# A change to a kernel

A Trainium2 kernel in raw Bass. Each change is traced through the code before it is run; then its result is given, and at the end why.

## The inputs

From the reference program:

~~~python
kernel_name = 'mk_adj_preln_d4_adj_r2_d3ea9e'
~~~

The reference program's inputs, by name, type and shape:

~~~text
x: float32 [8, 1024, 256]
adj: float32 [8, 1024, 1024]
L0_gnn_Wq_w: float32 [256, 256]
L0_gnn_Wq_b: float32 [256]
L0_gnn_Wk_w: float32 [256, 256]
L0_gnn_Wk_b: float32 [256]
L0_gnn_Wv_w: float32 [256, 256]
L0_gnn_Wv_b: float32 [256]
L1_gnn_w: float32 [256, 256]
L2_gnn_W: float32 [256, 512]
L3_gnn_Wv: float32 [256, 256]
L3_gnn_bv: float32 [256]
L3_gnn_aw: float32 [512, 1]
L3_gnn_ab: float32 [1]
L3_gnn_Wk: float32 [3, 256, 256]
L3_gnn_bk: float32 [3, 256]
~~~

## The kernel

This version passes the check below.

~~~python
from contextlib import ExitStack
import concourse.bass as bass
from concourse import mybir
F32 = mybir.dt.float32
F32R = mybir.dt.float32r
ALU = mybir.AluOpType
ACT = mybir.ActivationFunctionType
P = 128
B, N, D = 8, 1024, 256
NB = N // P
FB = D // P
CH = 512
BPC = CH // P
NT = NB * (N // CH)
NV = NT // 2
RW = D + 2
ACCS = 4
S_BANK = 4
HRING = 3
R3_RING = 3
RING = 3
LN_EPS, DEG_EPS, SUM_EPS = 1e-5, 1e-6, 1e-12
LNS = 4 * NB
RES = 5 * NB
ENDS = {0: BPC, BPC: BPC + 1, BPC + 1: NB}
DEN = NB + len(ENDS)
RDEN = 2 * len(ENDS) + 1
L0, L1, L2, L3A, L3B = (NB * k for k in range(5))
BLOCKS_PE = "O4 T0 O5 T1 J0 O6 T2 J1 T3 J2 O7 T4 J3 T5 J4 F0 T6 J5 F1 T7 J6 F2 J7 F3 F4 F5 F6 F7"
BLOCKS_ACT = "N0 H0 N1 N2 H1 R0 N3 H2 R1 N4 H3 R2 N5 H4 R3 N6 H5 R4 H6 R5 N7 H7 R6 R7"
BLOCKS_DVE = ("X0 S0 X1 S1 X2 S2 H0 X3 S3 H1 X4 S4 R0 H2 R1 X5 S5 H3 X6 S6 R2 H4 R3 X7 S7 H5 R4 H6 R5 "
              "H7 R6 R7 Q0")
WEIGHTS_PE = ("O4 T0 O5 T1 J0 O6 T2 J1 I0 T3 J2 T4 I1 O7 J3 I2 T5 I3 G0 J4 G1 T6 J5 I4 T7 J6 G2 I5 J7 "
              "G3 I6 G4 I7 G5 V0 G6 V1 V2 V3 G7 V4 V5 V6 V7")
WEIGHTS_ACT = ("N0 H0 N1 N2 H1 R0 N3 H2 R1 N4 H3 R2 N5 H4 R3 N6 C0 N7 H5 G0 R4 H6 E0 H7 G1 R5 R6 E1 W0 "
               "G2 R7 E2 C1 W1 G3 G4 E3 W2 G5 E4 W3 E5 W4 G6 E6 W5 G7 E7 W6 W7 K0 K1 K2 K3")
WEIGHTS_DVE = ("X0 S0 X1 S1 X2 S2 H0 X3 S3 H1 X4 S4 R0 H2 R1 X5 S5 H3 X6 S6 R2 H4 X7 S7 R3 L0 H5 R4 H6 "
               "L1 H7 P0 R5 R6 L2 P1 R7 L3 P2 L4 P3 L5 P4 L6 P5 L7 P6 D0 Y0 Y1 Y2 Y3 P7")
WEIGHTS_POOL = ("N0 N1 N2 N3 R0 N4 R1 N5 R2 N6 R3 N7 R4 R5 W0 R6 R7 W1 W2 W3 W4 W5 W6 W7 S0 S1 S2 S3 S4 "
                "K4 K5 K6 K7 S5 S6 S7 B0 B1")
TAIL_PE = "E0 E1 T4 E2 T5 E3 J4 T6 J5 T7 F4 J6 F5 J7 F6 F7"
TAIL_ACT = "N4 N5 H4 N6 H5 N7 R4 H6 R5 H7 R6 R7"
TAIL_DVE = "X4 S4 X5 X6 S5 X7 S6 S7 H4 H5 R4 H6 R5 H7 R6 R7"
FIRST_ACT = "N0 N1 N2 H0 H1 N3 H2 N4 H3 N5 H4 N6 H5 N7 H6 H7"
LAST_PE = "T0 T1 E0 E1 E2 T2 E3 T3 F4 T4 F5 T5 F6 T6 F7 T7 O4 t0 t1 O5 t2 O6 t3 O7"
LAST_ACT = "N0 N1 N2 H0 H1 K4 K5 K6 K7 N3 H2 N4 H3 N5 H4 N6 H5 N7 H6 H7 t0 t1 t2 t3"
LAST_DVE = ("S0 S1 S2 K0 K1 K2 K3 S3 S4 D4 Y4 D5 Y5 H0 Y6 Y7 H1 S5 H2 S6 H3 S7 H4 H5 H6 X0 H7 X1 X2 "
            "X3 X4 t0 t1 X5 t2 X6 t3 X7")
def gnn_program(nc, x_d, adjT_d, Wq_d, Wk_d, bq_d, bk_d, WvT_d, bv_d, w1_d, w2_d,
                wv3T_d, bv3_d, aw_d, ab_d, wk2_d, wk10_d, bk3_d, out_d):
    ctx = ExitStack()
    with ctx:
        def sb(name, shape, dt=F32):
            return ctx.enter_context(nc.sbuf_tensor(name, shape, dt))
        def sem(name):
            return ctx.enter_context(nc.semaphore(name))
        KB = 1024
        base = -(-nc.sbuf_base // 32) * 32
        sb("slab", [P, 108 * KB // 4])
        def at(name, shape, dt, off):
            return nc.alloc_sbuf_tensor_at(name, shape, dt, offset=base + off)
        a_hi = at("a_hi", [P, NB, N], F32R, 0)
        a_lo = at("a_lo", [P, NB, N], F32R, 32 * KB)
        a_work = at("a_work", [P, NB, N], F32, 32 * KB)
        t_hi = at("t_hi", [P, FB, N], F32R, 64 * KB)
        t_lo = at("t_lo", [P, FB, N], F32R, 72 * KB)
        terms = at("terms", [P, 7, BPC, D], F32, 64 * KB)
        G1, OWN = 0, 5
        si = at("si", [P, N], F32, 72 * KB)
        si2 = at("si2", [P, N], F32, 76 * KB)
        r3 = at("r3", [P, R3_RING, D + 2], F32, 80 * KB)
        p_hi = at("p_hi", [P, RING, CH], F32R, 80 * KB)
        p_lo = at("p_lo", [P, RING, CH], F32R, 86 * KB)
        p_work = at("p_work", [P, RING, CH], F32, 86 * KB)
        ht_hi = at("ht_hi", [P, FB, N], F32R, 92 * KB)
        ht_lo = at("ht_lo", [P, FB, N], F32R, 100 * KB)
        wq_raw = at("wq_raw", [P, FB, D], F32, 0)
        wk_raw = at("wk_raw", [P, FB, D], F32, 2 * KB)
        wv_raw = at("wv_raw", [P, FB, D], F32, 32 * KB)
        w1_raw = at("w1_raw", [P, FB, D], F32, 34 * KB)
        wv3_raw = at("wv3_raw", [P, FB, D], F32, 8 * KB)
        wk2_raw = at("wk2_raw", [P, FB, D], F32, 36 * KB)
        w2_raw = at("w2_raw", [P, FB, 2 * D], F32, 38 * KB)
        wk10_raw = at("wk10_raw", [P, FB, 2 * D], F32, 42 * KB)
        bk3_raw = at("bk3_raw", [P, 3, D], F32, 46 * KB)
        bq_raw = at("bq_raw", [P, FB], F32, 23 * KB)
        bk_raw = at("bk_raw", [P, FB], F32, 23 * KB + 32)
        bv3_raw = at("bv3_raw", [P, FB], F32, 23 * KB + 64)
        aw_raw = at("aw_raw", [P, 2, FB], F32, 23 * KB + 96)
        ab_raw = at("ab_raw", [P, 1], F32, 23 * KB + 128)
        bb = at("bb", [P, 2, FB], F32, 23 * KB + 160)
        aws = at("aws", [P, FB], F32, 23 * KB + 192)
        ones = at("ones", [P, P], F32, 24 * KB)
        sums = at("sums", [P, 2], F32, 25 * KB)
        bk_two = at("bk_two", [P, D], F32, 49 * KB)
        x_in = sb("x_in", [P, NB, D])
        x = sb("x", [P, NB, D])
        r_hi = [sb(f"r{k}_hi", [P, NB, RW], F32R) for k in range(2)]
        r_lo = [sb(f"r{k}_lo", [P, NB, RW], F32R) for k in range(2)]
        adj_in = sb("adj_in", [P, 2, 2, CH])
        wm = [sb(f"wm_{s}", [P, FB, D], F32R) for s in ("hi", "lo")]
        wv = [sb(f"wv_{s}", [P, FB, RW], F32R) for s in ("hi", "lo")]
        w1 = [sb(f"w1_{s}", [P, FB, D], F32R) for s in ("hi", "lo")]
        w2 = [sb(f"w2_{s}", [P, FB, 2 * D], F32R) for s in ("hi", "lo")]
        wk2 = [sb(f"wk2_{s}", [P, FB, RW], F32R) for s in ("hi", "lo")]
        wk10 = [sb(f"wk10_{s}", [P, FB, 2 * D], F32R) for s in ("hi", "lo")]
        bv_row = sb("bv_row", [P, D])
        bk_row = sb("bk_row", [P, D])
        h = sb("h", [P, HRING, D])
        u = sb("u", [P, 2, D])
        ident = sb("ident", [P, P])
        bn = sb("bn", [P, NB, 6])
        mv = sb("mv", [P, NB, 2])
        ve = sb("ve", [P, NB])
        rstd = sb("rstd", [P, NB])
        nmr = sb("nmr", [P, NB])
        minus_half = sb("minus_half", [P, 1])
        tc = sb("tc", [P, FB])
        g0 = sb("g0", [P, 1])
        s0 = sb("s0", [P, 1])
        g = sb("g", [P, NB])
        sj8 = sb("sj8", [P, NB])
        sj2 = sb("sj2", [P, NB])
        den = sb("den", [P, NB])
        rden = sb("rden", [P, NB])
        ps = ctx.enter_context(nc.psum_tensor("ps", [P, 8, CH], F32))
        passed_sp, passed_v, passed_p = sem("passed_sp"), sem("passed_v"), sem("passed_p")
        w_loaded, w_more_loaded = sem("w_loaded"), sem("w_more_loaded")
        x_loaded, stored = sem("x_loaded"), sem("stored")
        adj_loaded = [sem("adj_loaded0"), sem("adj_loaded1")]
        setup_v, setup_p, setup_a, setup_pe = sem("setup_v"), sem("setup_p"), sem("setup_a"), sem("setup_pe")
        bn_done, mv_done = sem("bn_done"), sem("mv_done")
        ve_done, rstd_done, nmr_done = sem("ve_done"), sem("rstd_done"), sem("nmr_done")
        xb_done = sem("xb_done")
        h_done, hthi_done = sem("h_done"), sem("hthi_done")
        tr_done = sem("tr_done")
        htlo_done = sem("htlo_done")
        pj_done, rhi_done, rlo_done = sem("pj_done"), sem("rhi_done"), sem("rlo_done")
        tp_done, thi_done, tlo_done = sem("tp_done"), sem("thi_done"), sem("tlo_done")
        s_done, exp_done, mul_done = sem("s_done"), sem("exp_done"), sem("mul_done")
        phi_done, plo_done, pv_done = sem("phi_done"), sem("plo_done"), sem("pv_done")
        ahi_done, alo_done = sem("ahi_done"), sem("alo_done")
        res_done, res_read = sem("res_done"), sem("res_read")
        den_done, rden_done, x2_done, out_done = sem("den_done"), sem("rden_done"), sem("x2_done"), sem("out_done")
        si_done, si_read = sem("si_done"), sem("si_read")
        leaky_done, e3_done = sem("leaky_done"), sem("e3_done")
        mul3_done, whi_done, wlo_done = sem("mul3_done"), sem("whi_done"), sem("wlo_done")
        r3_done, sj_done = sem("r3_done"), sem("sj_done")
        gh_done, g1_done, own_done = sem("gh_done"), sem("g1_done"), sem("own_done")
        ghi_done, glo_done, glo_late_done = sem("ghi_done"), sem("glo_done"), sem("glo_late_done")
        SETUP_BB = 2 + 2 + 1 + 3
        SETUP_T = SETUP_BB + (2 + 1 + 2) * FB
        SETUP_V = SETUP_T + 2 * FB + 4
        SETUP_P = 3 + 5 + 2
        WEIGHTS = ((wv, wv_raw), (w1, w1_raw), (w2, w2_raw), (wk2, wk2_raw), (wk10, wk10_raw))
        R_OF = {L0: 0, L1: 1, L2: 0, L3A: 1, L3B: 0}
        N_W, N_W_MORE = 8, 7
        def tr_bank(l, j):
            return 7 if j % 2 == 0 or (l == 1 and j < BPC) else 5
        def pj_bank(l, j):
            if l == 0:
                return (6, 7)[j % 2]
            return 6 if j % 2 == 0 or (l == 1 and j < BPC) else 4
        def last_use(bank, l, j):
            q = l * NB + j
            return next((p + 1 for p in range(q - 1, -1, -1) if bank(*divmod(p, NB)) == bank(l, j)), 0)
        T_BANKS = (7, 5, 7, 5)
        SI_BANKS = (0, 1)
        GH_BANKS = (2, 3, 7, 6, 5, 4, 7, 6)
        NEXT = 4
        def term(which, j):
            return terms[:, which + j // BPC, j % BPC]
        def bank_of(k):
            return slice(k.start % ACCS, k.start % ACCS + k.stop - k.start)
        def blk(j):
            return slice(j * P, (j + 1) * P)
        def pair(v):
            c, m = v // (NB // 2), v % (NB // 2) * 2
            return slice(m, m + 2), chunk(c)
        def chunk(c):
            return slice(c * CH, (c + 1) * CH)
        block = ctx.enter_context(nc.Block())
        @block.sync
        def _(sp):
            def halves(w):
                return w.rearrange("(a p) n -> p a n", p=P)
            def load_x(i):
                sp.dma_start(x_in[:], x_d[bass.ds(i, 1)].rearrange("b (j p) d -> p (b j) d", p=P)
                             if not isinstance(i, int) else
                             x_d[i].rearrange("(j p) d -> p j d", p=P)).then_inc(x_loaded, 16)
            def load_adj(i, s):
                c, pair_of = s % 8 // 4, s % 4
                src = adjT_d[i] if isinstance(i, int) else adjT_d[bass.ds(i, 1)]
                if isinstance(i, int):
                    src = src.rearrange("(a m p) n -> a p m n", m=2, p=P)[pair_of][:, :, chunk(c)]
                else:
                    src = src.rearrange("b (a m p) n -> a p (b m) n", m=2, p=P)[pair_of][:, :, chunk(c)]
                sp.dma_start(adj_in[:, s % 2], src).then_inc(adj_loaded[s % 2], 16)
            def freed(i, s):
                if s <= 9:
                    sp.wait_ge(mul_done, i * NT + 2 * (s - 1))
                    sp.sem_inc(passed_sp, 1)
                    sp.wait_ge(alo_done, i * NV + s - 1)
                else:
                    sp.wait_ge(mul3_done, i * NV + s - 9)
                sp.sem_inc(passed_sp, 1)
            def graph(i, more):
                for s in range(2, 8):
                    freed(i, s)
                    load_adj(i, s)
                sp.wait_ge(res_read, i * RES + L1)
                sp.sem_inc(passed_sp, 1)
                load_x(i + 1 if more else i)
                for s in range(8, 16):
                    freed(i, s)
                    load_adj(i, s)
                if more:
                    for s in range(16, 18):
                        freed(i, s)
                        load_adj(i + 1, s - 16)
            for dst, src in (
                (wk_raw[:], halves(Wk_d)), (wq_raw[:], halves(Wq_d)), (bq_raw[:], bq_d), (bk_raw[:], bk_d),
                (wv3_raw[:], halves(wv3T_d)), (bv3_raw[:], bv3_d), (aw_raw[:], aw_d),
                (ab_raw[:], ab_d.partition_broadcast(P)),
            ):
                sp.dma_start(dst, src).then_inc(w_loaded, 16)
            load_x(0)
            for k, (dst, src) in enumerate((
                (wv_raw[:], halves(WvT_d)), (bv_row[:], bv_d.partition_broadcast(P)),
                (w1_raw[:], halves(w1_d)), (w2_raw[:], halves(w2_d)), (wk2_raw[:], halves(wk2_d)),
                (wk10_raw[:], halves(wk10_d)), (bk3_raw[:], bk3_d.partition_broadcast(P)),
            )):
                sp.dma_start(dst, src).then_inc(w_more_loaded, 16)
                if k == 1:
                    for s in range(2):
                        load_adj(0, s)
            with sp.Fori(0, B - 1) as i:
                graph(i, True)
            graph(B - 1, False)
        @block.gpsimd
        def _(pool):
            gp = nc.gpsimd
            gp.memset(ident[:], 0.0).then_inc(setup_p, 1)
            gp.memset(minus_half[:], -0.5).then_inc(setup_p, 1)
            pool.wait_ge(setup_p, 2)
            gp.affine_select(out=ident[:], in_=ident[:], compare_op=ALU.not_equal, fill=1.0, base=0,
                             pattern=[[-1, P]], channel_multiplier=1).then_inc(setup_p, 1)
            def rstds(i, l, j):
                q = l * NB + j + 1
                pool.wait_ge(mv_done, i * LNS + q)
                pool.sem_inc(passed_p, 1)
                gp.tensor_scalar(ve[:, j:j + 1], mv[:, j, 1:2], LN_EPS, 1.0, ALU.add, ALU.mult).then_inc(ve_done, 1)
                pool.wait_ge(ve_done, i * LNS + q)
                gp.tensor_tensor(rstd[:, j:j + 1], ve[:, j:j + 1], minus_half[:], ALU.pow).then_inc(rstd_done, 1)
                pool.wait_ge(rstd_done, i * LNS + q)
                pool.sem_inc(passed_p, 1)
                gp.tensor_scalar(nmr[:, j:j + 1], mv[:, j, 0:1], rstd[:, j:j + 1], -1.0,
                                 ALU.mult, ALU.mult).then_inc(nmr_done, 1)
            def split_adj(i, v):
                mb, n = pair(v)
                pool.wait_ge(ahi_done, i * NV + v + 1)
                gp.tensor_tensor(a_lo[:, mb, n], adj_in[:, v % 2], a_hi[:, mb, n].bitcast(F32),
                                 ALU.subtract).then_inc(alo_done, 1)
            def w_split(i, v):
                mb, n = pair(v)
                pool.wait_ge(whi_done, i * NV + v + 1)
                gp.tensor_tensor(a_lo[:, mb, n], a_work[:, mb, n], a_hi[:, mb, n].bitcast(F32),
                                 ALU.subtract).then_inc(wlo_done, 1)
            def split_r(i, j):
                pool.wait_ge(rhi_done, i * LNS + 3 * NB + j + 1)
                gp.tensor_tensor(r_lo[1][:, j, 0:D], r3[:, j % R3_RING, 0:D], r_hi[1][:, j, 0:D].bitcast(F32),
                                 ALU.subtract).then_inc(rlo_done, 1)
            def own3(i, c):
                pool.wait_ge(g1_done, i * NB + (c + 1) * BPC)
                gp.tensor_tensor(terms[:, OWN + c], terms[:, OWN + c],
                                 bk_row[:].unsqueeze(1).broadcast_to([P, BPC, D]), ALU.add).then_inc(own_done, 1)
            def split_g(i, j):
                pool.wait_ge(ghi_done, i * NB + j + 1)
                gp.tensor_tensor(r_lo[0][:, j, 0:D], term(G1, j), r_hi[0][:, j, 0:D].bitcast(F32),
                                 ALU.subtract).then_inc(glo_late_done, 1)
            for j in range(NB):
                rstds(0, 0, j)
            steps = [3]
            def link(ins):
                steps[0] += 1
                ins.then_inc(setup_p, 1)
                pool.wait_ge(setup_p, steps[0])
            pool.wait_ge(w_more_loaded, 16 * N_W_MORE)
            for k, ((hi, lo), raw) in enumerate(WEIGHTS):
                width = raw.shape[2]
                pool.wait_ge(setup_a, k + 1)
                link(gp.tensor_tensor(lo[:, :, 0:width], raw[:], hi[:, :, 0:width].bitcast(F32), ALU.subtract))
            link(gp.tensor_tensor(bk_two[:], bk3_raw[:, 0], bk3_raw[:, 1], ALU.add))
            link(gp.tensor_tensor(bk_row[:], bk_two[:], bk3_raw[:, 2], ALU.add))
            assert steps[0] == SETUP_P
            with pool.Fori(0, B) as i:
                for v in range(NV):
                    split_adj(i, v)
                    for j in range(2 * v, min(2 * v + 2, NB)):
                        pool.wait_ge(h_done, i * LNS + j + 1)
                        gp.tensor_tensor(x_in[:, j], x_in[:, j], bv_row[:], ALU.add).then_inc(xb_done, 1)
                    for j in {4: (0, 1, 2), 5: (3,)}.get(v, ()):
                        rstds(i, 1, j)
                for j in range(BPC, NB):
                    rstds(i, 1, j)
                for j in range(NB):
                    rstds(i, 2, j)
                for what, j in WEIGHTS_POOL.split():
                    if what == "S":
                        rstds(i, NEXT, int(j))
                    else:
                        {"N": lambda i, j: rstds(i, 3, j), "R": split_r, "W": w_split, "B": own3,
                         "K": split_g}[what](i, int(j))
        @block.scalar
        def _(act):
            sc = nc.scalar
            def norm(i, l, j):
                q = l * NB + j + 1
                act.wait_ge(nmr_done, i * LNS + q)
                if q > HRING:
                    act.wait_ge(tr_done, i * LNS + q - HRING)
                src = x_in if l in (0, NEXT) else x
                sc.activation(h[:, (q - 1) % HRING], src[:, j], ACT.Relu, bias=nmr[:, j:j + 1],
                              scale=rstd[:, j:j + 1]).then_inc(h_done, 1)
            def ht(i, l, j):
                act.wait_ge(tr_done, i * LNS + l * NB + j + 1)
                sc.copy(ht_hi[:, :, blk(j)],
                        ps[:, tr_bank(l, j), 0:D].rearrange("p (a n) -> p a n", a=FB)).then_inc(hthi_done, 1)
            def right(i, l, j):
                k = l % 2
                act.wait_ge(pj_done, i * LNS + l * NB + j + 1)
                if l == 2:
                    sc.copy(term(OWN, j), ps[:, pj_bank(l, j), D:2 * D])
                if l == 3:
                    if j >= R3_RING:
                        act.wait_ge(rlo_done, i * LNS + l * NB + j - R3_RING + 1)
                        act.wait_ge(sj_done, i * NB + j - R3_RING + 1)
                        act.wait_ge(si_done, i * NB + j - R3_RING + 1)
                    sc.copy(r3[:, j % R3_RING], ps[:, pj_bank(l, j), 0:D + 2]).then_inc(r3_done, 1)
                sc.copy(r_hi[k][:, j, 0:D], ps[:, pj_bank(l, j), 0:D]).then_inc(rhi_done, 1)
            def adj_hi(i, v):
                mb, n = pair(v)
                act.wait_ge(adj_loaded[v % 2], i * 128 + 16 * (v // 2 + 1))
                sc.copy(a_hi[:, mb, n], adj_in[:, v % 2]).then_inc(ahi_done, 1)
            def t_split(i, l, v):
                db, c = v // 2, v % 2
                act.wait_ge(tp_done, i * 4 + l + v + 1)
                sc.activation(t_hi[:, db, chunk(c)], ps[:, T_BANKS[v]], ACT.Identity,
                              bias=tc[:, db:db + 1]).then_inc(thi_done, 1)
            def weighed(i, t):
                c, m = divmod(t, NB)
                if m == NB - 1:
                    act.wait_ge(res_done, i * RES + (c + 1) * BPC)
                else:
                    act.wait_ge(pv_done, i * (NT - 2) + t - c + 1)
            def expo(i, t):
                m = t % NB
                if t < NB:
                    act.wait_ge(rlo_done, i * LNS + t + 1)
                act.wait_ge(s_done, i * NT + t + 1)
                if t >= RING:
                    weighed(i, t - RING)
                sc.activation(p_work[:, t % RING], ps[:, S_BANK + t % 2], ACT.Exp,
                              bias=g[:, m:m + 1]).then_inc(exp_done, 1)
            def p_split(i, t):
                act.wait_ge(mul_done, i * NT + t + 1)
                sc.copy(p_hi[:, t % RING], p_work[:, t % RING]).then_inc(phi_done, 1)
            def si_copy(i, c):
                act.wait_ge(si_done, i * NB + (c + 1) * BPC)
                sc.copy(si[:, chunk(c)], ps[:, SI_BANKS[c]]).then_inc(si_read, 1)
                sc.mul(si2[:, chunk(c)], ps[:, SI_BANKS[c]], 0.2).then_inc(si_read, 1)
            def exp3(i, v):
                mb, n = pair(v)
                act.wait_ge(sj_done, i * NB + mb.stop)
                for m in range(mb.start, mb.stop):
                    act.wait_ge(leaky_done, i * NT + 2 * v + m - mb.start + 1)
                    sc.activation(a_work[:, m, n], a_work[:, m, n], ACT.Exp,
                                  bias=sj2[:, m:m + 1]).then_inc(e3_done, 1)
            def w_split(i, v):
                mb, n = pair(v)
                act.wait_ge(mul3_done, i * NV + v + 1)
                sc.copy(a_hi[:, mb, n], a_work[:, mb, n]).then_inc(whi_done, 1)
            def g1_copy(i, k):
                act.wait_ge(gh_done, i * NB + k + 1)
                sc.copy(terms[:, k // BPC:k // BPC + OWN + 1:OWN, k % BPC],
                        ps[:, GH_BANKS[k]].rearrange("p (a n) -> p a n", a=2)).then_inc(g1_done, 1)
            def g_split(i, j):
                act.wait_ge(res_read, i * RES + L3A + j + 1)
                sc.copy(r_hi[0][:, j, 0:D], term(G1, j)).then_inc(ghi_done, 1)
            AFTER = {9: [(norm, 0)], 10: [(norm, 1), (norm, 2)], 11: [(ht, 0)],
                     12: [(ht, 1), (right, 0), (norm, 3)], 13: [(ht, 2), (right, 1)],
                     14: [(ht, 3), (right, 2)], 15: [(right, 3)]}
            steps = {"N": norm, "H": ht, "R": right, "C": lambda i, l, c: si_copy(i, c),
                     "E": lambda i, l, v: exp3(i, v),
                     "W": lambda i, l, v: w_split(i, v), "G": lambda i, l, k: g1_copy(i, k),
                     "K": lambda i, l, j: g_split(i, j), "t": t_split}
            for what, j in FIRST_ACT.split():
                steps[what](0, 0, int(j))
            act.wait_ge(w_more_loaded, 16 * N_W_MORE)
            for (hi, lo), raw in WEIGHTS:
                sc.copy(hi[:, :, 0:raw.shape[2]], raw[:]).then_inc(setup_a, 1)
            act.wait_ge(setup_v, SETUP_T)
            for v in range(4):
                t_split(0, 0, v)
            act.wait_ge(setup_v, SETUP_V)
            with act.Fori(0, B) as i:
                right(i, 0, 0)
                right(i, 0, 1)
                expo(i, 0)
                adj_hi(i, 0)
                for t in range(NT):
                    if t + 1 < NT:
                        expo(i, t + 1)
                    if t == 0:
                        right(i, 0, 2)
                    p_split(i, t)
                    if t % 2 == 1 and t + 1 < NT:
                        adj_hi(i, (t + 1) // 2)
                    if t < 5:
                        right(i, 0, t + 3)
                    for what, j in AFTER.get(t, ()):
                        what(i, 1, j)
                for l, order in ((1, TAIL_ACT), (2, BLOCKS_ACT), (3, WEIGHTS_ACT)):
                    for what, j in order.split():
                        steps[what](i, l, int(j))
                for what, j in LAST_ACT.split():
                    steps[what](i, NEXT, int(j))
                for c in range(2):
                    act.wait_ge(out_done, i * NB + (c + 1) * BPC)
                    act.dma_start(out_d[bass.ds(i, 1)].rearrange("b (c j p) d -> c p (b j) d", c=2, p=P)[c],
                                  x[:, c * BPC:(c + 1) * BPC]).then_inc(stored, 16)
            act.wait_ge(stored, 16 + 32 * B)
        @block.vector
        def _(dve):
            ve_ = nc.vector
            steps = [0]
            def link(ins):
                steps[0] += 1
                ins.then_inc(setup_v, 1)
                dve.wait_ge(setup_v, steps[0])
            def split(w, dst, src):
                link(ve_.tensor_copy(dst(w[0]), src))
                link(ve_.tensor_tensor(dst(w[1]), src, dst(w[0]).bitcast(F32), ALU.subtract))
            for k in range(2):
                ve_.memset(r_hi[k][:, :, D:D + 1].bitcast(F32), 1.0)
                ve_.memset(r_hi[k][:, :, D + 1:RW].bitcast(F32), 0.0)
                link(ve_.memset(r_lo[k][:, :, D:RW].bitcast(F32), 0.0))
            for w in wv:
                link(ve_.memset(w[:, :, D:RW].bitcast(F32), 0.0))
            link(ve_.memset(ones[:], 1.0))
            def stats(i, l, j):
                q = l * NB + j + 1
                if l in (0, NEXT):
                    if j == 0:
                        dve.wait_ge(x_loaded, i * 16 + (16 if l == 0 else 32))
                elif l == 3:
                    dve.wait_ge(x2_done, i * NB + j + 1)
                else:
                    dve.wait_ge(res_read, i * RES + (l - 1) * NB + j + 1)
                src = x_in if l in (0, NEXT) else x
                ve_.bn_stats(bn[:, j], src[:, j]).then_inc(bn_done, 1)
                dve.wait_ge(bn_done, i * LNS + q)
                dve.sem_inc(passed_v, 1)
                ve_.bn_aggr(mv[:, j], bn[:, j]).then_inc(mv_done, 1)
            def ht(i, l, j):
                dve.wait_ge(hthi_done, i * LNS + l * NB + j + 1)
                ve_.tensor_tensor(ht_lo[:, :, blk(j)], ps[:, tr_bank(l, j), 0:D].rearrange("p (a n) -> p a n", a=FB),
                                  ht_hi[:, :, blk(j)].bitcast(F32), ALU.subtract).then_inc(htlo_done, 1)
            def right(i, l, j):
                k = l % 2
                dve.wait_ge(rhi_done, i * LNS + l * NB + j + 1)
                last = ps[:, pj_bank(l, j), D:D + 1]
                if l == 0:
                    ve_.tensor_scalar(g[:, j:j + 1], last, g0[:], None, ALU.add)
                ve_.tensor_tensor(r_lo[k][:, j, 0:D], ps[:, pj_bank(l, j), 0:D],
                                  r_hi[k][:, j, 0:D].bitcast(F32), ALU.subtract).then_inc(rlo_done, 1)
            def right3(i, j):
                dve.wait_ge(r3_done, i * NB + j + 1)
                last = r3[:, j % R3_RING, D:D + 1]
                ve_.tensor_scalar(sj8[:, j:j + 1], last, s0[:], 0.8, ALU.add, ALU.mult)
                ve_.tensor_scalar(sj2[:, j:j + 1], last, s0[:], 0.2, ALU.add, ALU.mult).then_inc(sj_done, 1)
            def res0(i, j):
                dve.wait_ge(res_done, i * RES + L0 + j + 1)
                if j in ENDS:
                    k, n = slice(j, ENDS[j]), list(ENDS).index(j)
                    dve.wait_ge(res_done, i * RES + L0 + k.stop)
                    ve_.reciprocal(rden[:, k], ps[:, bank_of(k), D]).then_inc(rden_done, 1)
                    dve.wait_ge(rden_done, i * RDEN + n + 1)
                if j == 0:
                    dve.wait_ge(stored, i * 32 + 16)
                dve.wait_ge(xb_done, i * NB + j + 1)
                ve_.scalar_tensor_tensor(out=x[:, j], in0=ps[:, j % ACCS, 0:D], scalar=rden[:, j:j + 1],
                                         in1=x_in[:, j], op0=ALU.mult, op1=ALU.add).then_inc(res_read, 1)
            def res1(i, j):
                dve.wait_ge(res_done, i * RES + L1 + j + 1)
                ve_.tensor_scalar(den[:, j:j + 1], ps[:, j % ACCS, D:D + 1], DEG_EPS, None,
                                  ALU.max).then_inc(den_done, 1)
                ve_.tensor_tensor(x[:, j], ps[:, j % ACCS, 0:D], x[:, j], ALU.add).then_inc(res_read, 1)
            def divide2(i, _):
                dve.wait_ge(den_done, i * DEN + NB)
                ve_.reciprocal(rden[:], den[:]).then_inc(rden_done, 1)
            def res2(i, j):
                dve.wait_ge(res_done, i * RES + L2 + j + 1)
                if j == 0:
                    dve.wait_ge(rden_done, i * RDEN + len(ENDS) + 1)
                ve_.scalar_tensor_tensor(out=u[:, j % 2], in0=ps[:, j % ACCS, 0:D], scalar=rden[:, j:j + 1],
                                         in1=term(OWN, j), op0=ALU.mult, op1=ALU.add).then_inc(res_read, 1)
                dve.wait_ge(res_read, i * RES + L2 + j + 1)
                ve_.scalar_tensor_tensor(out=x[:, j], in0=u[:, j % 2], scalar=0.0, in1=x[:, j],
                                         op0=ALU.max, op1=ALU.add).then_inc(x2_done, 1)
            def divide(i, j):
                k, n = slice(j, ENDS[j]), list(ENDS).index(j)
                dve.wait_ge(res_done, i * RES + L3A + k.stop)
                ve_.tensor_scalar(den[:, k], ps[:, bank_of(k), D], SUM_EPS, None, ALU.add).then_inc(den_done, 1)
                dve.wait_ge(den_done, i * DEN + NB + n + 1)
                ve_.reciprocal(rden[:, k], den[:, k]).then_inc(rden_done, 1)
                dve.wait_ge(rden_done, i * RDEN + len(ENDS) + 1 + n + 1)
            def res3a(i, j):
                ve_.scalar_tensor_tensor(out=term(G1, j), in0=ps[:, j % ACCS, 0:D], scalar=rden[:, j:j + 1],
                                         in1=term(G1, j), op0=ALU.mult, op1=ALU.add).then_inc(res_read, 1)
            def split_g(i, j):
                dve.wait_ge(ghi_done, i * NB + j + 1)
                ve_.tensor_tensor(r_lo[0][:, j, 0:D], term(G1, j), r_hi[0][:, j, 0:D].bitcast(F32),
                                  ALU.subtract).then_inc(glo_done, 1)
            def res3b(i, j):
                dve.wait_ge(res_done, i * RES + L3B + j + 1)
                dve.wait_ge(own_done, i * 2 + j // BPC + 1)
                ve_.scalar_tensor_tensor(out=u[:, j % 2], in0=ps[:, j % ACCS, 0:D], scalar=rden[:, j:j + 1],
                                         in1=term(OWN, j), op0=ALU.mult, op1=ALU.add).then_inc(res_read, 1)
                dve.wait_ge(res_read, i * RES + L3B + j + 1)
                ve_.scalar_tensor_tensor(out=x[:, j], in0=u[:, j % 2], scalar=0.0, in1=x[:, j],
                                         op0=ALU.max, op1=ALU.add).then_inc(out_done, 1)
            def adj_loads(i, s):
                dve.wait_ge(adj_loaded[s % 2], i * 128 + 16 * (s // 2 + 1))
            def product(i, t):
                c, m = divmod(t, NB)
                adj = adj_in[:, t // 2 % 2, t % 2]
                if t % 2 == 0:
                    adj_loads(i, t // 2)
                dve.wait_ge(exp_done, i * NT + t + 1)
                ve_.tensor_tensor(p_work[:, t % RING], p_work[:, t % RING], adj, ALU.mult).then_inc(mul_done, 1)
            def p_split(i, t):
                dve.wait_ge(phi_done, i * NT + t + 1)
                ve_.tensor_tensor(p_lo[:, t % RING], p_work[:, t % RING],
                                  p_hi[:, t % RING].bitcast(F32), ALU.subtract).then_inc(plo_done, 1)
            def product3(i, v):
                mb, n = pair(v)
                adj_loads(i, NV + v)
                dve.wait_ge(e3_done, i * NT + 2 * v + 2)
                ve_.tensor_tensor(a_work[:, mb, n], a_work[:, mb, n], adj_in[:, v % 2],
                                  ALU.mult).then_inc(mul3_done, 1)
            def leaky(i, v):
                mb, n = pair(v)
                dve.wait_ge(sj_done, i * NB + mb.stop)
                dve.wait_ge(si_read, i * 4 + (2 if v < NV // 2 else 4))
                for m in range(mb.start, mb.stop):
                    ve_.scalar_tensor_tensor(out=a_work[:, m, n], in0=si[:, n], scalar=sj8[:, m:m + 1],
                                             in1=si2[:, n], op0=ALU.add, op1=ALU.max).then_inc(leaky_done, 1)
            AFTER = {8: [(stats, 0)], 9: [(stats, 1), (stats, 2)], 10: [(stats, 3)], 11: [(ht, 0)],
                     12: [(ht, 1), (right, 0)], 13: [(ht, 2), (right, 1)], 14: [(ht, 3), (right, 2)],
                     15: [(right, 3)]}
            def t_split(i, l, v):
                db, c = v // 2, v % 2
                dve.wait_ge(thi_done, i * 4 + l + v + 1)
                ve_.scalar_tensor_tensor(out=t_lo[:, db, chunk(c)], in0=ps[:, T_BANKS[v]],
                                         scalar=tc[:, db:db + 1], in1=t_hi[:, db, chunk(c)].bitcast(F32),
                                         op0=ALU.add, op1=ALU.subtract).then_inc(tlo_done, 1)
            dve.wait_ge(w_loaded, 16 * N_W)
            link(ve_.tensor_tensor(bb[:, 0], bq_raw[:], bk_raw[:], ALU.mult))
            link(ve_.tensor_tensor(aws[:], aw_raw[:, 0], aw_raw[:, 1], ALU.add))
            link(ve_.tensor_tensor(bb[:, 1], bv3_raw[:], aws[:], ALU.mult))
            assert steps[0] == SETUP_BB
            for j in range(NB):
                stats(0, 0, j)
            dve.wait_ge(setup_pe, 1)
            for fb in range(FB):
                split(wm, lambda w: w[:, fb], ps[:, fb, 0:D])
                link(ve_.tensor_copy(tc[:, fb:fb + 1], ps[:, 2 + fb, 1:2]))
                ht(0, 0, 2 * fb)
                ht(0, 0, 2 * fb + 1)
            for fb in range(FB):
                split(wv, lambda w: w[:, fb, D:D + 1], ps[:, 2 + fb, 0:1])
            assert steps[0] == SETUP_T
            for j in range(4, NB):
                ht(0, 0, j)
            t_split(0, 0, 0)
            for fb in range(FB):
                split(wk2, lambda w: w[:, fb, D:D + 2], ps[:, 2 + fb, 2:4])
            t_split(0, 0, 1)
            link(ve_.tensor_copy(sums[:, 0:1], ps[:, 4, 0:1]))
            link(ve_.tensor_copy(sums[:, 1:2], ps[:, 4, 1:2]))
            link(ve_.tensor_copy(g0[:], sums[:, 0:1]))
            link(ve_.tensor_tensor(s0[:], sums[:, 1:2], ab_raw[:], ALU.add))
            assert steps[0] == SETUP_V
            t_split(0, 0, 2)
            t_split(0, 0, 3)
            ve_.memset(u[:, 0, 0:1], 0.0).then_inc(stored, 16)
            with dve.Fori(0, B) as i:
                right(i, 0, 0)
                right(i, 0, 1)
                product(i, 0)
                right(i, 0, 2)
                for t in range(NT):
                    if t + 1 < NT:
                        product(i, t + 1)
                    p_split(i, t)
                    if t < 5:
                        right(i, 0, t + 3)
                    if t == NB:
                        for j in range(BPC):
                            res0(i, j)
                    for what, j in AFTER.get(t, ()):
                        what(i, 1, j)
                for l, res, order in ((1, res0, TAIL_DVE), (2, res1, BLOCKS_DVE), (3, res2, WEIGHTS_DVE)):
                    steps = {"X": res, "S": lambda i, j: stats(i, l, j), "H": lambda i, j: ht(i, l, j),
                             "R": right3 if l == 3 else lambda i, j: right(i, l, j), "L": leaky, "P": product3, "Q": divide2, "D": divide, "Y": res3a}
                    for what, j in order.split():
                        steps[what](i, int(j))
                for what, j in LAST_DVE.split():
                    {"K": split_g, "D": divide, "Y": res3a, "X": res3b, "S": lambda i, j: stats(i, NEXT, j),
                     "H": lambda i, j: ht(i, NEXT, j), "t": lambda i, v: t_split(i, NEXT, v)}[what](i, int(j))
        @block.tensor
        def _(pe):
            mm = nc.tensor.matmul
            pe.wait_ge(w_loaded, 16 * N_W)
            pe.wait_ge(setup_v, SETUP_BB)
            for fb in range(FB):
                for ob in range(FB):
                    mm(ps[:, fb, 0:D], wk_raw[:, ob, blk(fb)], wq_raw[:, ob], start=ob == 0, stop=ob == 1)
                for w, vec, col in ((wk_raw, bq_raw[:].unsqueeze(1), 0), (wq_raw, bk_raw[:].unsqueeze(1), 1),
                                    (wv3_raw, aw_raw[:], 2)):
                    for ob in range(FB):
                        mm(ps[:, 2 + fb, col:col + vec.shape[1]], w[:, ob, blk(fb)], vec[:, :, ob],
                           start=ob == 0 and col == 0, stop=ob == 1, skip_group_check=True)
            pe.wait_ge(setup_p, 3)
            for ob in range(FB):
                last = mm(ps[:, 4, 0:2], ones[:], bb[:, :, ob], start=ob == 0, stop=ob == 1)
            last.then_inc(setup_pe, 1)
            def three(out, a_hi_, a_lo_, b_hi, b_lo, first, last):
                mm(out, a_hi_, b_hi, start=first, stop=False)
                mm(out, a_hi_, b_lo, start=False, stop=False)
                return mm(out, a_lo_, b_hi, start=False, stop=last)
            def tr(i, l, j):
                q = l * NB + j
                pe.wait_ge(h_done, i * LNS + q + 1)
                if last_use(tr_bank, l, j):
                    pe.wait_ge(htlo_done, i * LNS + last_use(tr_bank, l, j))
                for fb in range(FB):
                    last = nc.tensor.transpose(ps[:, tr_bank(l, j), blk(fb)], h[:, q % HRING, blk(fb)], ident[:])
                last.then_inc(tr_done, 1)
            def pj(i, l, j):
                q = l * NB + j
                w = (wv, w1, w2, wk2)[l]
                width = w[0].shape[2]
                pe.wait_ge(htlo_done, i * LNS + q + 1)
                if (l, j) == (0, 1):
                    pe.wait_ge(tlo_done, i * 4 + 3)
                if l == 3 and j >= 2:
                    pe.wait_ge(rhi_done, i * LNS + last_use(pj_bank, l, j))
                elif last_use(pj_bank, l, j):
                    pe.wait_ge(rlo_done, i * LNS + last_use(pj_bank, l, j))
                if l == 1 and j == 0:
                    pe.wait_ge(setup_v, SETUP_V)
                    pe.wait_ge(setup_p, SETUP_P)
                for fb in range(FB):
                    last = three(ps[:, pj_bank(l, j), 0:width], ht_hi[:, fb, blk(j)], ht_lo[:, fb, blk(j)],
                                 w[0][:, fb], w[1][:, fb], fb == 0, fb == FB - 1)
                last.then_inc(pj_done, 1)
            def agg(i, a, m, j, wait=None):
                k = R_OF[a]
                n = a + j
                if m == 0 and n >= ACCS and n - L3A not in range(ACCS):
                    pe.wait_ge(res_read, i * RES + n - ACCS + 1)
                width = D if a in (L2, L3B) else RW
                last = three(ps[:, j % ACCS, 0:width], a_hi[:, m, blk(j)], a_lo[:, m, blk(j)],
                             r_hi[k][:, m, 0:width], r_lo[k][:, m, 0:width], m == 0, m == NB - 1)
                if m == NB - 1:
                    last.then_inc(res_done, 1)
            def group(i, a, m):
                if a == L3B:
                    pe.wait_ge(glo_late_done, i * BPC + m - BPC + 1)
                else:
                    pe.wait_ge(rlo_done, i * LNS + a + m + 1)
                for j in range(BPC):
                    agg(i, a, m, j)
            def single(i, a, j):
                for m in range(NB):
                    agg(i, a, m, j)
            def score(i, t):
                c, m = divmod(t, NB)
                if t == 0:
                    pe.wait_ge(tlo_done, i * 4 + 4)
                if t >= 2:
                    pe.wait_ge(exp_done, i * NT + t - 1)
                for db in range(FB):
                    last = three(ps[:, S_BANK + t % 2], t_hi[:, db, blk(m)], t_lo[:, db, blk(m)],
                                 ht_hi[:, db, chunk(c)], ht_lo[:, db, chunk(c)], db == 0, db == FB - 1)
                last.then_inc(s_done, 1)
            def weigh(i, t):
                c, m = divmod(t, NB)
                pe.wait_ge(plo_done, i * NT + t + 1)
                if t < NB:
                    pe.wait_ge(rlo_done, i * LNS + t + 1)
                for j in range(BPC):
                    n = c * BPC + j
                    if m == 0 and n >= ACCS:
                        pe.wait_ge(res_read, i * RES + n - ACCS + 1)
                    last = three(ps[:, j, 0:RW], p_hi[:, t % RING, blk(j)], p_lo[:, t % RING, blk(j)],
                                 r_hi[0][:, m], r_lo[0][:, m], m == 0, m == NB - 1)
                    if m == NB - 1:
                        last.then_inc(res_done, 1)
                    elif j == BPC - 1:
                        last.then_inc(pv_done, 1)
            def run(i, l, a, order):
                f = {L0: L1, L1: L2, L3B: L3B}.get(a)
                for what, j in order.split():
                    j = int(j)
                    if what == "T":
                        tr(i, l, j)
                    elif what == "J":
                        pj(i, l, j)
                    elif what == "O":
                        single(i, a, j)
                    elif what == "F":
                        group(i, f, j)
                    elif what == "I":
                        si_row(i, j)
                    elif what == "G":
                        gh(i, j)
                    elif what == "t":
                        t_product(i, l, j)
                    elif what == "V":
                        weighed(i, j)
                    else:
                        early(i, f, j)
            def early(i, a, j):
                if j == 0:
                    if a == L3B:
                        pe.wait_ge(glo_done, i * BPC + BPC)
                    else:
                        pe.wait_ge(rlo_done, i * LNS + a + BPC)
                        pe.wait_ge(alo_done, i * NV + NV)
                for m in range(BPC):
                    agg(i, a, m, j)
            def t_product(i, l, v):
                db, c = v // 2, v % 2
                pe.wait_ge(htlo_done, i * LNS + l * NB + NB)
                if v >= 2:
                    pe.wait_ge(tlo_done, i * 4 + l + v - 1)
                for fb in range(FB):
                    last = three(ps[:, T_BANKS[v]], wm[0][:, fb, blk(db)], wm[1][:, fb, blk(db)],
                                 ht_hi[:, fb, chunk(c)], ht_lo[:, fb, chunk(c)], fb == 0, fb == FB - 1)
                last.then_inc(tp_done, 1)
            def si_row(i, j):
                c = j // BPC
                pe.wait_ge(r3_done, i * NB + j + 1)
                if j % BPC == 0:
                    pe.wait_ge(res_read, i * RES + L2 + BPC + SI_BANKS[c] + 1)
                nc.tensor.transpose(ps[:, SI_BANKS[c], blk(j % BPC)],
                                    r3[:, j % R3_RING, D + 1:D + 2].broadcast_to([P, P]),
                                    ident[:]).then_inc(si_done, 1)
            def gh(i, k):
                if k < 2:
                    pe.wait_ge(res_read, i * RES + L2 + BPC + GH_BANKS[k] + 1)
                elif k in (2, 4):
                    pe.wait_ge(htlo_done, i * LNS + LNS + k // 2 - 2)
                elif k in (3, 5):
                    pe.wait_ge(rhi_done, i * LNS + LNS + k // 2 - 2)
                else:
                    pe.wait_ge(g1_done, i * NB + k - 3)
                for fb in range(FB):
                    last = three(ps[:, GH_BANKS[k]], ht_hi[:, fb, blk(k)], ht_lo[:, fb, blk(k)],
                                 wk10[0][:, fb], wk10[1][:, fb], fb == 0, fb == FB - 1)
                last.then_inc(gh_done, 1)
            def weighed(i, v):
                c = v // (NB // 2)
                if v == 0:
                    pe.wait_ge(g1_done, i * NB + 2)
                    pe.wait_ge(si_read, i * 4 + 4)
                    pe.wait_ge(rlo_done, i * LNS + LNS)
                pe.wait_ge(wlo_done, i * NV + v + 1)
                for m in range(2 * v % NB, 2 * v % NB + 2):
                    for j in range(c * BPC, (c + 1) * BPC):
                        agg(i, L3A, m, j)
            AFTER = {10: [(tr, 0)], 11: [(tr, 1), (pj, 0)], 12: [(tr, 2), (pj, 1)],
                     13: [(tr, 3), (pj, 2)], 14: [(pj, 3)]}
            for j in range(NB):
                tr(0, 0, j)
            pe.wait_ge(setup_v, SETUP_T)
            for v in range(4):
                t_product(0, 0, v)
            pe.wait_ge(setup_p, 3 + 1)
            with pe.Fori(0, B) as i:
                pj(i, 0, 0)
                pj(i, 0, 1)
                score(i, 0)
                score(i, 1)
                pj(i, 0, 2)
                pj(i, 0, 3)
                for t in range(NT):
                    if t + 2 < NT:
                        score(i, t + 2)
                    if t < 4:
                        pj(i, 0, t + 4)
                    weigh(i, t)
                    for what, j in AFTER.get(t, ()):
                        what(i, 1, j)
                run(i, 1, L0, TAIL_PE)
                run(i, 2, L1, BLOCKS_PE)
                run(i, 3, L2, WEIGHTS_PE)
                pe.wait_ge(g1_done, i * NB + NB)
                pe.wait_ge(si_read, i * 4 + 4)
                run(i, NEXT, L3B, LAST_PE)
def kernel(x, adj, L0_gnn_Wq_w, L0_gnn_Wq_b, L0_gnn_Wk_w, L0_gnn_Wk_b, L0_gnn_Wv_w, L0_gnn_Wv_b,
           L1_gnn_w, L2_gnn_W, L3_gnn_Wv, L3_gnn_bv, L3_gnn_aw, L3_gnn_ab, L3_gnn_Wk, L3_gnn_bk):
    import numpy as np
    import concourse.bacc as bacc
    from concourse.bass_utils import run_bass_kernel_spmd
    def col(v):
        return np.asarray(v).reshape(-1, P).T
    def row(v):
        return np.asarray(v).reshape(1, -1)
    Wk, W2 = np.asarray(L3_gnn_Wk), np.asarray(L2_gnn_W)
    arrays = {
        "x": x,
        "adjT": np.asarray(adj).transpose(0, 2, 1),
        "wq": L0_gnn_Wq_w, "wk": L0_gnn_Wk_w,
        "bq": col(L0_gnn_Wq_b), "bk": col(L0_gnn_Wk_b),
        "wvT": np.asarray(L0_gnn_Wv_w).T, "bv": row(L0_gnn_Wv_b),
        "w1": L1_gnn_w,
        "w2": np.concatenate([W2[:, D:].T, W2[:, :D].T], axis=1),
        "wv3T": np.asarray(L3_gnn_Wv).T, "bv3": col(L3_gnn_bv),
        "aw": np.asarray(L3_gnn_aw).reshape(2, FB, P).transpose(2, 0, 1), "ab": row(L3_gnn_ab),
        "wk2": Wk[2], "wk10": np.concatenate([Wk[1], Wk[0]], axis=1),
        "bk3": L3_gnn_bk,
    }
    nc = bacc.Bacc("TRN2", target_bir_lowering=False, num_devices=1)
    arrays = {f"{n}_dram": np.ascontiguousarray(a) for n, a in arrays.items()}
    args = [nc.dram_tensor(n, a.shape, mybir.dt.from_np(a.dtype), kind="ExternalInput").ap()
            for n, a in arrays.items()]
    out = nc.dram_tensor("out_dram", (B, N, D), F32, kind="ExternalOutput").ap()
    gnn_program(nc, *args, out)
    r = run_bass_kernel_spmd(nc, [arrays], core_ids=[0])
    return r.results[0]["out_dram"]
~~~

## The check

Each version is built for the chip and then run in the instruction-level simulator with its race detector on. The run must end, and the outputs must be finite and agree with the reference within bounds. A version can fail by a data race, a semaphore race, a deadlock, NaN or inf, wrong values, a read of memory that it has not written, or a refusal by the build. The simulator fills memory that was never written with NaN and refuses most reads of bytes that still belong to an earlier tile. The race detector takes semaphore waits and drains, with what follows from them, as order. Queue order serves between TensorE's matmuls and transposes, except in the row-tile case below; on another engine it does not order a compute instruction's write after an earlier compute instruction's read, whatever the distance. It also counts as data races, when nothing orders them, two engines on one PSUM bank and 32-partition quadrant, reads included; two matmuls from different row tiles of one tiling mode into one bank and quadrant; and two Pool instructions in which different Q7 cores both read or both write the same 16 partitions, the cores being counted from each operand's start partition. A wait on an engine's compute instruction covers its earlier compute instructions. Most reads of SBUF or PSUM bytes last written under another tensor's name are refused, padding included.

## Change 1, to the kernel above

~~~diff
--- before.py
+++ after.py
@@ -256,11 +256,6 @@
                 pool.sem_inc(passed_p, 1)
                 gp.tensor_scalar(nmr[:, j:j + 1], mv[:, j, 0:1], rstd[:, j:j + 1], -1.0,
                                  ALU.mult, ALU.mult).then_inc(nmr_done, 1)
-            def split_adj(i, v):
-                mb, n = pair(v)
-                pool.wait_ge(ahi_done, i * NV + v + 1)
-                gp.tensor_tensor(a_lo[:, mb, n], adj_in[:, v % 2], a_hi[:, mb, n].bitcast(F32),
-                                 ALU.subtract).then_inc(alo_done, 1)
             def w_split(i, v):
                 mb, n = pair(v)
                 pool.wait_ge(whi_done, i * NV + v + 1)
@@ -295,7 +290,6 @@
             assert steps[0] == SETUP_P
             with pool.Fori(0, B) as i:
                 for v in range(NV):
-                    split_adj(i, v)
                     for j in range(2 * v, min(2 * v + 2, NB)):
                         pool.wait_ge(h_done, i * LNS + j + 1)
                         gp.tensor_tensor(x_in[:, j], x_in[:, j], bv_row[:], ALU.add).then_inc(xb_done, 1)
@@ -543,6 +537,13 @@
                 dve.wait_ge(phi_done, i * NT + t + 1)
                 ve_.tensor_tensor(p_lo[:, t % RING], p_work[:, t % RING],
                                   p_hi[:, t % RING].bitcast(F32), ALU.subtract).then_inc(plo_done, 1)
+            def split_adj(i, v):
+                mb, n = pair(v)
+                if v == 0:
+                    dve.wait_ge(setup_p, SETUP_P)
+                dve.wait_ge(ahi_done, i * NV + v + 1)
+                ve_.tensor_tensor(a_lo[:, mb, n], adj_in[:, v % 2], a_hi[:, mb, n].bitcast(F32),
+                                  ALU.subtract).then_inc(alo_done, 1)
             def product3(i, v):
                 mb, n = pair(v)
                 adj_loads(i, NV + v)
@@ -606,6 +607,8 @@
                     p_split(i, t)
                     if t < 5:
                         right(i, 0, t + 3)
+                    if t % 2 == 1:
+                        split_adj(i, t // 2)
                     if t == NB:
                         for j in range(BPC):
                             res0(i, j)
~~~

### Trace

1. Hunks in order.
 - Pool loses the definition of `split_adj` (reads `adj_in`, `a_hi`; writes `a_lo`; waits `ahi_done`; increments `alo_done`).
 - Pool's loop loses the call for each `v`, keeping the `x_in` adds and `rstds`.
 - Vector gains `split_adj`, the same operation plus `setup_p >= SETUP_P` at `v == 0`.
 - Vector's attention loop calls it at odd `t`, after `p_split` and the possible `right`, before the AFTER list.

2. Is the operation legal on Vector? Each operand is [P, 2, 512] in SBUF, starting at partition 0, so there is no quadrant mismatch. Writing an F32R tensor from a subtract is the form `p_lo` already has. No PSUM is touched and no space is added.

3. Call coverage: t=1 gives v=0, t=3 gives v=1, t=9 gives v=4, t=15 gives v=7. That is eight increments per graph, matching `i * NV + v + 1`. Nothing else increments `alo_done`, and Vector issues them in order.

4. Can Vector hang on `ahi_done`? Scalar issues `adj_hi(0)` before its loop and `adj_hi(v)` in trip 2v-1, before that trip's AFTER list. Vector reaches split v in trip 2v+1, after `p_split(2v+1)`, whose `phi_done` comes from Scalar trip 2v+1. Scalar has therefore already passed `adj_hi(v)`. For v=7 that is trip 13 against `phi_done` of trip 15; for v=0 it is pre-loop. The new wait never asks for anything later than `phi_done` does.

5. Can the DMA feed hang? `freed(i, s)` wants `mul_done >= 2(s-1)` and `alo_done >= s-1`.
 - s=2: products 0 and 1, split 0. Split 0 comes at t=1, but `product(i, 2)` in that trip comes earlier. It needs load s=1, which is already queued. `product(i, 4)` at t=3 needs s=2, and split 0 was at t=1.
 - Middle, s=5: `product(i, 10)` at t=9 needs `alo_done` 4, met by split 3 at t=7.
 - s=7: `product(i, 14)` at t=13 needs split 5, at t=11.
 - s=8 needs split 6 (t=13), s=9 needs split 7 (t=15); both precede `product3`.
 Scalar's `adj_hi(v)` in trip 2v-1 needs load v, hence split v-2 at Vector trip 2v-3. No cycle appears. `load_x` between s=7 and s=8 waits for all eight `res0` in TAIL_DVE, which need nothing from load 8.

6. Does split v read a landed `adj_in` slot that is not overwritten? `product(i, 2v)` waits `adj_loaded`, and `adj_hi` does too. The reload of that slot is s=v+2, needing `alo_done >= v+1`, exactly this split's completion. At s=9, slot 1 waits for count 8.

7. First writes of `a_lo` overlay the raw weights from 32 KB and `bk_two` at 49 KB. Scalar's readers precede `setup_a`; Pool's readers end in the chain counted by `steps[0] == SETUP_P`, 3+5+2 = 10. Is the order that Pool's own `link` waits gave replaced? `dve.wait_ge(setup_p, SETUP_P)` does so. Pool's setup needs only prologue work, so this wait cannot cycle.

8. Second graph: PE reads `a_lo` for L3B until LAST_PE ends. Scalar's `adj_hi(i+1, 0)` follows `expo`, which waits `s_done` of `score(i+1, 0)`, issued after those matmuls. TensorE matmuls complete in program order. `ahi_done` carries this to Vector. Pool's `w_split` writes were waited for by PE through `wlo_done`, so they are covered as well.

9. Readers of the new `a_lo`: `early(i, L1, 0)` waits `alo_done >= i * NV + NV` ahead of every L1 aggregation, and TAIL_PE starts with E0. L2 follows. `leaky` overwrites the area only after `si_read`, reached through PE; chunk 0 needs I3, after O7, and chunk 1 needs I7.

10. Pool without its `ahi_done` waits runs ahead. Is `x_in[:, j]` then written too soon? `h_done >= i * LNS + j + 1` covers Scalar's `norm` read of that block, and through `nmr_done`, `mv_done` and `bn_done` also the statistics read and load. `res0` waits `xb_done`; the next `load_x` waits `res_read`. `bv_row` is covered by `w_more_loaded`.

11. Pool's layer 1 `rstds` overwrites `ve`, `rstd` and `nmr`. Its `mv_done` wait, with the earlier `h_done` wait, follows the old reads by Pool and Scalar. Nobody used `alo_done` for other Pool bytes: its waiters are SP for `adj_in` and PE for `a_lo`.

12. Riskiest new access is Vector's first `a_lo` write over raw weights Pool still splits; `dve.wait_ge(setup_p, SETUP_P)` closes it. The arithmetic is unchanged and no fault was found, so a pass is forecast.

Verdict before the run: it passes the check (chance of passing: 94 in 100).

### Result

The version passed the check. It also gave the right result on a Trainium2 chip.

## Why change 1 passed

A near version failed with a data race:

~~~text
RaceCondition: Single-core race (core 0)
WRITE(a_lo_50) without proper synchronization with prior op READ(wk2_raw_68) which is Pool instruction #36, but this WRITE is only synchronized with Pool instructions through #33.
Prior Instruction I-407 :  PL TensorTensor wait:S[setup_a]>=4 out=[dt.float32r@wk2_lo_set:[[516, 128], [258, 2], [1, 256]]] in=[dt.float32@wk2_raw_68_set:[[512, 128], [1, 512]], dt.float32@wk2_hi_set:[[516, 128], [258, 2], [1, 256]]] op=AluOpType.subtract  update:S[setup_p]++1
[cut]
~~~

From that version to this one:

~~~diff
--- before.py
+++ after.py
@@ -540,4 +540,6 @@
             def split_adj(i, v):
                 mb, n = pair(v)
+                if v == 0:
+                    dve.wait_ge(setup_p, SETUP_P)
                 dve.wait_ge(ahi_done, i * NV + v + 1)
                 ve_.tensor_tensor(a_lo[:, mb, n], adj_in[:, v % 2], a_hi[:, mb, n].bitcast(F32),
~~~

The weak point is Vector's first write of `a_lo`. At `v == 0` it covers 32 to 34 KB and 36 to 38 KB of the slab, where `wv_raw` and `wk2_raw` lie. Pool still reads those raw weights in its setup chain. While Pool did the split itself, each `link` wait on `setup_p` stood before its loop. On Vector, `dve.wait_ge(setup_p, SETUP_P)` takes that place: 3 + 5 + 2 = 10 covers all five weight subtracts and both `bk_two` operations. One wait suffices because later splits follow it on the same queue.

The near version lacks exactly these two lines. Its message names WRITE(`a_lo_50`) against Pool #36, READ(`wk2_raw_68`), with order only through #33. `WEIGHTS` runs wv, w1, w2, wk2, so #33 is the `wv` subtract, `setup_p` 4. That likely reached Vector through PE's `pe.wait_ge(setup_p, 3 + 1)` and the scores. PE's own wait for `SETUP_P` comes only at `pj(i, 1, 0)`, in trip 11, after split 0 in trip 1. The rule comes from the message and the stated check: reads on another engine need a wait before the overwrite.

The trace in hindsight. The forecast was right. Step 7 decided it, and step 12 named the same access and closing line; the near run confirms both. One phrase in step 5 is false: "all eight `res0` in TAIL_DVE". `TAIL_DVE` holds only X4 to X7; blocks 0 to 3 are done in the loop at `t == NB`. The `res_read` wait of 8 is right and needs no later load, so the conclusion stands. The recounted split trips (2v + 1), `adj_hi` trips (2v - 1) and `alo_done` counts hold. The pass settles the doubts on feed deadlock and on Pool running ahead in `x_in`. No step rested on left-out lines.

To carry over. When an operation moves to another engine and writes a region overlaid on setup data, list the old engine's earlier reads of those bytes and check that the new engine waits for the last of them, since a wait passed on by a third engine may cover only part.
